# A change to a kernel

A Trainium2 kernel in raw Bass. Each change is traced through the code before it is run; then its result is given, and at the end why.

## The inputs

From the reference program:

~~~python
kernel_name = 'mk_early_fusion_d1_tok_img512_r4_da41ed'
~~~

The reference program's inputs, by name, type and shape:

~~~text
x: float32 [128, 3, 176, 208]
txt: float32 [128, 32, 128]
L0_tok_W: float32 [128, 768]
L0_tok_b: float32 [128]
L0_tok_cls_token: float32 [1, 1, 128]
L0_tok_pos_emb: float32 [1, 144, 1]
L0_attn_We1: float32 [128, 256]
L0_attn_be1: float32 [256]
L0_attn_We2: float32 [256, 128]
L0_attn_be2: float32 [128]
L0_attn_Wk1: float32 [128, 256]
L0_attn_bk1: float32 [256]
L0_attn_Wk2: float32 [256, 128]
L0_attn_bk2: float32 [128]
L0_ffn_Wr: float32 [128, 8]
L0_ffn_W1: float32 [8, 128, 512]
L0_ffn_b1: float32 [8, 512]
L0_ffn_W2: float32 [8, 512, 128]
L0_ffn_b2: float32 [8, 128]
~~~

## The kernel

This version passes the check below. Parts that the changes do not touch are left out, as marked.

~~~python
import concourse.bass as bass
from concourse import mybir
from contextlib import ExitStack
IMGS = 128
PATCHES = 143
TXT = 32
TOK = 1 + PATCHES + TXT
HALF = TOK // 2
D = 128
PK = 6
PAIRS = IMGS // 2
IMG_ROWS1 = 1 + PATCHES - HALF
HID = 256
DA = 64
E = 8
F = 512
FT = F // 128
CAP = 1024
CH = CAP // 128
COLS = 2 * IMGS
BLK = COLS // 128
EPS = 1e-5
GRP = 128 // E
GN = HALF * COLS // GRP
HI_BITS = 14
LO_BITS = 16
TW = HALF + 2
def fusion_program(nc, x, txt, tok_w, tok_b, cls, pos, w_up, b_up, w_e2, b_e2, w_kq, b_kq,
                   wr, w1, b1, w2, b2, ident, upto, after, before, group, rank, number, out):
    f32, bf16, i32, u16 = mybir.dt.float32, mybir.dt.bfloat16, mybir.dt.int32, mybir.dt.uint16
    ALU = mybir.AluOpType
    ACT = mybir.ActivationFunctionType
    AX = mybir.AxisListType
    pair_rows = out.rearrange("(t m) (c p) d -> t p (m c) d", m=2, c=2)
    rows_dram = out.rearrange("i n d -> (i n) d")
    xm_dram = nc.dram_tensor("xm_dram", (IMGS * TOK, D), mybir.dt.float32, kind="Internal").ap()
    xm_pairs = xm_dram.rearrange("(t c p) d -> t p c d", c=4, p=HALF)
    lg_dram = nc.dram_tensor("lg_dram", (E, HALF * COLS), mybir.dt.float32, kind="Internal").ap()
    ctx = ExitStack()
    with ctx:
        def sb(name, shape, dt=f32):
            return ctx.enter_context(nc.sbuf_tensor(name, shape, dt))
        def sem(name):
            return ctx.enter_context(nc.semaphore(name))
# ... lines 45 to 57 left out
        tokw_s = sb("tokw_s", [128, PK, D])
        tokb_s = sb("tokb_s", [D, 1])
        cls_s = sb("cls_s", [D, 1])
        pos_s = sb("pos_s", [HALF, 2])
        wup_s = sb("wup_s", [D, 4, 128])
        bup_s = sb("bup_s", [128, 4])
        we2_s = sb("we2_s", [128, 2, D])
        be2_s = sb("be2_s", [128, D])
        wkq_s = sb("wkq_s", [128, 2, 128])
        bkq_s = sb("bkq_s", [128, 1])
        wr_s = sb("wr_s", [D, E])
        w1_s = sb("w1_s", [D, E, F])
        b1_s = sb("b1_s", [128, E, FT])
        w2_s = sb("w2_s", [128, E, FT, D])
        b2_s = sb("b2_s", [128, E, D])
        xs = sb("xs", [128, 2, PK, 2 * PATCHES])
        hT = sb("hT", [D, 2, 2, TOK])
        h0 = sb("h0", [HALF, 2, 2, 2, D])
        st1 = sb("st1", [HALF, 4, 6])
        mv1 = sb("mv1", [HALF, 4, 2])
        rs1 = sb("rs1", [HALF, 2, 4])
        xn = sb("xn", [HALF, 4, D])
        xnT = sb("xnT", [D, 2 * TOK])
        hid = sb("hid", [128, 4, 2 * TOK])
        kT = sb("kT", [DA, 2 * TOK])
        qT = sb("qT", [DA, 2 * TOK])
        emb = sb("emb", [HALF, 4, D])
        nmax = sb("nmax", [HALF, 4])
        rsum = sb("rsum", [HALF, 4])
        rinv = sb("rinv", [HALF, 4])
        prob = sb("prob", [HALF, 4, TOK])
        probT = sb("probT", [HALF, 2, 2, TOK])
        h1 = sb("h1", [HALF, 2, 4, D])
        st2 = sb("st2", [HALF, 4, 6])
# ... lines 92 to 117 left out
        kbit = sb("kbit", [128, 1])
        cnt = sb("cnt", [128, 1])
        cntg = sb("cntg", [HALF, E])
        shared = sb("shared", [128, 2 * FT * 512])
        scan = shared[0:HALF, 0:E * COLS].rearrange("p (e c) -> p e c", e=E)
        gteq = shared[0:HALF, E * COLS:2 * E * COLS].bitcast(bf16).rearrange("p (w e c) -> p w e c", w=2, e=E)
        gt, eq = gteq[:, 0], gteq[:, 1]
# ... lines 125 to 133 left out
        begun = sb("begun", [128, 2, BLK, CAP], bf16)
        passed = sb("passed", [128, CH, HALF], bf16)
        slot = sb("slot", [128, 2, CH])
        place = sb("place", [128, 2, CH])
        row = sb("row", [128, E, CH], i32)
        g = sb("g", [128, 3, CH, D])
        gT = sb("gT", [D, 2, CH, 128])
        vexp = sb("vexp", [128, E, CH])
        val = sb("val", [128, E, CH])
        act1 = shared[:, :].rearrange("p (k f n) -> p k f n", k=2, f=FT)
        y = lg_y[:, :].rearrange("p (k c d) -> p k c d", k=4, c=4)
        B = [ctx.enter_context(nc.psum_tensor(f"bank{n}", [128, 512], f32)) for n in range(8)]
        s_w = sem("weights_loaded")
        s_w2 = sem("late_weights_loaded")
        s_const = sem("constants_made")
        s_ht0 = sem("class_column_set")
        s_x = [sem("x_loaded_0"), sem("x_loaded_1")]
        s_txt = [sem("txt_loaded_0"), sem("txt_loaded_1")]
        s_proj = sem("proj_done")
        s_hT = sem("hT_ready")
        s_t0 = sem("h_turned")
        s_h0 = sem("h0_ready")
        s_st1 = sem("stats1_ready")
        s_mv1 = sem("meanvar1_ready")
        s_r1 = [sem("variance1_plus_eps"), sem("rstd1_ready")]
        s_xn = sem("xn_ready")
        s_t1 = sem("xn_turned")
        s_xnT = sem("xnT_ready")
        s_up = sem("up_done")
        s_ra = sem("relu_by_act")
        s_rd = sem("relu_by_dve")
        s_kq = sem("kq_done")
        s_k = sem("kT_ready")
        s_q = sem("qT_ready")
        s_em = sem("emb_done")
# ... lines 169 to 185 left out
        s_lg = sem("logits_kept")
# ... lines 187 to 233 left out
        c_yb = sem("y_biased")
        c_y = sem("y_ready")
        c_sc = [sem("rows_added_0"), sem("rows_added_1")]
        NW = 17
        def slot16(t, par):
            return 8 * (t - par) + 16
        def wait(eng, s, value):
            if not isinstance(value, int) or value > 0:
                eng.wait_ge(s, value)
        def steps(eng, step):
            for t in range(-2, 2):
                step(t, t % 2)
            with eng.Fori(2, PAIRS - 3, 2) as i:
                step(i, 0)
                step(i + 1, 1)
            for t in range(PAIRS - 2, PAIRS + 1):
                step(t, t % 2)
        def there(t):
            return not isinstance(t, int) or 0 <= t < PAIRS
        block = ctx.enter_context(nc.Block())
        @block.sync
        def _(sp):
            for dst, src in ((tokw_s, tok_w), (tokb_s, tok_b), (cls_s, cls), (pos_s, pos),
                             (ident_s, ident), (wup_s, w_up), (bup_s, b_up), (we2_s, w_e2),
                             (be2_s, b_e2), (wkq_s, w_kq), (bkq_s, b_kq), (wr_s, wr),
                             (upto_s, upto), (after_s, after), (before_s, before), (group_s, group),
                             (number_s, number)):
                sp.dma_start(dst[:], src).then_inc(s_w, 16)
            def load_x(t, par):
                wait(sp, s_proj, t - 1)
                sp.dma_start(xs[:, par], x[t]).then_inc(s_x[par], 16)
            def load_txt(t, par):
                wait(sp, s_h1, t - 1)
                sp.dma_start(h0[IMG_ROWS1:HALF, par, :, 1, :], txt[t]).then_inc(s_txt[par], 16)
            def store(t, par):
                wait(sp, s_h1, t + 1)
                sp.dma_start(pair_rows[t], h1[:, par]).then_inc(s_out[par], 16)
            for t in range(2):
                load_x(t, t)
                load_txt(t, t)
            for dst, src in ((rank_u, rank), (w1_s, w1), (b1_s, b1), (w2_s, w2), (b2_s, b2)):
                sp.dma_start(dst[:], src).then_inc(s_w2, 16)
            def store_xm(t, par):
                wait(sp, s_xm, t + 1)
                sp.dma_start(xm_pairs[t], xm[:, par]).then_inc(s_xs[par], 16)
            def step(t, par):
                if there(t + 3):
                    load_x(t + 3, 1 - par)
                if there(t - 1):
                    store_xm(t - 1, 1 - par)
                store(t, par)
                if there(t + 2):
                    load_txt(t + 2, par)
            load_x(2, 0)
            for t in range(2):
                step(t, t)
            with sp.Fori(2, PAIRS - 5, 2) as i:
                step(i, 0)
                step(i + 1, 1)
            for t in range(PAIRS - 4, PAIRS):
                step(t, t % 2)
            store_xm(PAIRS - 1, 1)
            sp.wait_ge(s_lg, PAIRS)
            sp.dma_start(lg_dram.rearrange("e (p c) -> p e c", c=COLS), lg[:]).then_inc(b_ls, 16)
            sp.wait_ge(b_ls, 16)
            sp.dma_start(lgs[:], lg_dram.rearrange("e (k n) -> (e k) n", n=GN)).then_inc(b_ll, 16)
        @block.tensor
        def _(pe):
            pe.wait_ge(s_w, 16 * NW)
            pe.wait_ge(s_ht0, 1)
            def project(t, par):
                pe.wait_ge(s_x[par], slot16(t, par))
                wait(pe, s_hT, t - 1)
                wait(pe, s_lg, t - 2)
                for k in range(PK):
                    last = pe.matmul(B[par][:, 0:2 * PATCHES], tokw_s[:, k, :], xs[:, par, k, :],
                                     start=(k == 0), stop=(k == PK - 1))
                last.then_inc(s_proj, 1)
            def turn_h(t, par):
                pe.wait_ge(s_hT, t + 1)
                wait(pe, s_k, t)
                wait(pe, s_q, t)
                for m in range(2):
                    pe.transpose(B[6][0:HALF, (2 * m) * D:(2 * m + 1) * D], hT[:, par, m, 0:HALF],
                                 ident_s[:])
                    last = pe.transpose(B[6][0:IMG_ROWS1, (2 * m + 1) * D:(2 * m + 2) * D],
                                        hT[:, par, m, HALF:HALF + IMG_ROWS1], ident_s[:])
                last.then_inc(s_t0, 1)
            def turn_rows(bank, src, done):
                for c in range(4):
                    last = pe.transpose(bank[:, c * HALF:(c + 1) * HALF], src[:, c, :],
                                        ident_s[0:HALF, 0:HALF])
                last.then_inc(done, 1)
            def up(t):
                pe.wait_ge(s_xnT, t + 1)
                for m in range(4):
                    if m == 0:
                        wait(pe, s_pa, t)
                    if m == 1:
                        wait(pe, s_pd, t)
                    if m == 2:
                        pe.wait_ge(s_ra, 3 * t + 1)
                    if m == 3:
                        pe.wait_ge(s_ra, 3 * t + 2)
                    pe.matmul(B[2 + m % 2][:, 0:2 * TOK], wup_s[:, m, :], xnT[:], start=True,
                              stop=True).then_inc(s_up, 1)
            def keys(t):
                pe.wait_ge(s_ra, 3 * t + 2)
                for m in range(2):
                    last = pe.matmul(B[6][:, 0:2 * TOK], wkq_s[:, m, :], hid[:, m, :],
                                     start=(m == 0), stop=(m == 1))
                last.then_inc(s_kq, 1)
            def embed(t):
                pe.wait_ge(s_ra, 3 * t + 3)
                pe.wait_ge(s_rd, t + 1)
                wait(pe, s_h1, t)
                for c in range(4):
                    for m in range(2):
                        last = pe.matmul(B[7][0:HALF, c * D:(c + 1) * D],
                                         hid[:, 2 + m, c * HALF:(c + 1) * HALF], we2_s[:, m, :],
                                         start=(m == 0), stop=(m == 1))
                last.then_inc(s_em, 1)
            def scores(t, m):
                if m == 0:
                    pe.wait_ge(s_k, t + 1)
                    pe.wait_ge(s_q, t + 1)
                    wait(pe, s_exp, 2 * t - 1)
                if m == 1:
                    wait(pe, s_xmT, t)
                for c in range(2):
                    at = m * TOK + c * HALF
                    last = pe.matmul(B[4 + m][0:HALF, c * TOK:(c + 1) * TOK],
                                     qT[:, at:at + HALF], kT[:, m * TOK:(m + 1) * TOK],
                                     start=True, stop=True)
                last.then_inc(s_sc, 1)
            def turn_xm(t, par):
                pe.wait_ge(s_xm, t + 1)
                turn_rows(B[5], xm[:, par], s_t2)
            def logits(t, par):
                pe.wait_ge(s_xmT, t + 1)
                wait(pe, s_hT, t + 2 if not isinstance(t, int) else min(t + 2, PAIRS))
                wait(pe, s_lg, t - 1)
                for c in range(4):
                    last = pe.matmul(B[1 - par][0:HALF, 384 + c * E:384 + (c + 1) * E],
                                     xmT[:, c * HALF:(c + 1) * HALF], wr_s[:], start=True, stop=True)
                last.then_inc(s_l, 1)
            def turn_prob(t):
                for m in range(2):
                    pe.wait_ge(s_exp, 2 * t + 1 + m)
                    for kh in range(2):
                        for qh in range(2):
                            last = pe.transpose(
                                B[2 + m][0:HALF, kh * TOK + qh * HALF:kh * TOK + (qh + 1) * HALF],
                                prob[:, 2 * m + qh, kh * HALF:(kh + 1) * HALF],
                                ident_s[0:HALF, 0:HALF])
                    last.then_inc(s_ta, 1)
            def attend(t):
                pe.wait_ge(s_emb, t + 1)
                for m in range(2):
                    pe.wait_ge(s_pa if m == 0 else s_pd, t + 1)
                    for qh in range(2):
                        c = 2 * m + qh
                        for kh in range(2):
                            last = pe.matmul(B[7 - 2 * m][0:HALF, qh * D:(qh + 1) * D],
                                             probT[:, m, kh, qh * HALF:(qh + 1) * HALF],
                                             emb[:, 2 * m + kh, :], start=(kh == 0), stop=(kh == 1))
                    last.then_inc(s_o, 1)
            def step(t, par):
                if there(t):
                    up(t)
                    keys(t)
                    embed(t)
                if there(t + 1):
                    turn_h(t + 1, 1 - par)
                if there(t - 1):
                    turn_xm(t - 1, 1 - par)
                if there(t):
                    scores(t, 0)
                if there(t - 1):
                    logits(t - 1, 1 - par)
                if there(t):
                    scores(t, 1)
                if there(t + 2):
                    project(t + 2, par)
                if there(t):
                    turn_prob(t)
                if there(t + 1):
                    pe.wait_ge(s_xn, t + 2)
                    turn_rows(B[6], xn, s_t1)
                if there(t):
                    attend(t)
            steps(pe, step)
            pe.wait_ge(s_const, 2)
            def turn_spread(n):
                pe.wait_ge(b_sp, n)
                pe.transpose(B[n % 2][:, 0:128], spread[:], ident_s[:]).then_inc(b_sT, 1)
# ... lines 430 to 488 left out
            def val_logits(e):
                pe.wait_ge(c_gT, 2 * e + 2)
                for c in range(CH):
                    last = pe.matmul(B[0][:, c:c + 1], gT[:, e % 2, c, :], wr_s[:, e:e + 1],
                                     start=True, stop=True)
                last.then_inc(c_v, 1)
            def expert_up(n):
                e, q = n // 2, n % 2
                for f in range(FT):
                    k = n * FT + f
                    if k >= 4:
                        pe.wait_ge(c_ge, k - 3)
                    pe.matmul(B[2 + k % 4][:, :], w1_s[:, e, f * 128:(f + 1) * 128],
                              gT[:, e % 2, 4 * q:4 * q + 4, :], start=True, stop=True).then_inc(c_up, 1)
            def expert_down(n):
                e = n // 2
                pe.wait_ge(c_ge, FT * (n + 1))
                if n >= 2:
                    pe.wait_ge(c_yb, n - 1)
                for c in range(4):
                    for f in range(FT):
                        last = pe.matmul(B[6 + n % 2][:, c * D:(c + 1) * D],
                                         act1[:, n % 2, f, c * 128:(c + 1) * 128], w2_s[:, e, f, :],
                                         start=(f == 0), stop=(f == FT - 1))
                last.then_inc(c_dn, 1)
# ... lines 514 to 525 left out
            expert_down(2 * E - 1)
        @block.scalar
        def _(act):
            act.wait_ge(s_w, 16 * NW)
            for par in range(2):
                for m in range(2):
                    last = act.copy(hT[:, par, m, 0:1], cls_s[:])
            last.then_inc(s_ht0, 1)
            def keep_hT(t, par):
                act.wait_ge(s_proj, t + 1)
                wait(act, s_t0, t - 1)
                act.activation(hT[:, par, :, 1:1 + PATCHES],
                               B[par][:, 0:2 * PATCHES].rearrange("p (m n) -> p m n", m=2),
                               ACT.Identity, bias=tokb_s[:]).then_inc(s_hT, 1)
            def relus(t):
                for m in range(3):
                    act.wait_ge(s_up, 4 * t + 1 + m)
                    wait(act, s_kq if m < 2 else s_em, t)
                    act.activation(hid[:, m, :], B[2 + m % 2][:, 0:2 * TOK], ACT.Relu,
                                   bias=bup_s[:, m:m + 1]).then_inc(s_ra, 1)
            def keep_k(t):
                act.wait_ge(s_kq, t + 1)
                wait(act, s_sc, 2 * t)
                act.activation(kT[:], B[6][0:DA, 0:2 * TOK], ACT.Identity,
                               bias=bkq_s[0:DA, :]).then_inc(s_k, 1)
            def keep_xmT(t):
                act.wait_ge(s_t2, t + 1)
                wait(act, s_l, t)
                act.copy(xmT[:], B[5][:, 0:2 * TOK]).then_inc(s_xmT, 1)
            def keep_logits(t, par):
                act.wait_ge(s_l, t + 1)
                act.copy(lg[:, :, bass.ds(4 * t, 4)].rearrange("p e c -> p c e"),
                         B[1 - par][0:HALF, 384:384 + 4 * E].rearrange("p (c e) -> p c e", c=4)
                         ).then_inc(s_lg, 1)
            def exps(t):
                for m in range(2):
                    act.wait_ge(s_nm, 2 * t + 1 + m)
                    if m == 0:
                        wait(act, s_ta, 2 * t)
                        wait(act, s_ri, t)
                    for c in range(2):
                        k = 2 * m + c
                        last = act.activation(prob[:, k, :], B[4 + m][0:HALF, c * TOK:(c + 1) * TOK],
                                              ACT.Exp, bias=nmax[:, k:k + 1],
                                              accum_out=rsum[:, k:k + 1])
                    last.then_inc(s_exp, 1)
            def keep_probT(t):
                act.wait_ge(s_ta, 2 * t + 1)
                wait(act, s_o, 2 * t)
                act.copy(probT[:, 0, :, :], B[2][0:HALF, 0:2 * TOK].rearrange("p (k q) -> p k q", k=2)
                         ).then_inc(s_pa, 1)
            def keep_xnT(t):
                act.wait_ge(s_t1, t + 1)
                wait(act, s_up, 4 * t)
                act.copy(xnT[:], B[6][:, 0:2 * TOK]).then_inc(s_xnT, 1)
            def step(t, par):
                if there(t):
                    relus(t)
                    keep_k(t)
                if there(t - 1):
                    keep_xmT(t - 1)
                    keep_logits(t - 1, 1 - par)
                if there(t):
                    exps(t)
                if there(t + 2):
                    keep_hT(t + 2, par)
                if there(t):
                    keep_probT(t)
                if there(t + 1):
                    keep_xnT(t + 1)
            steps(act, step)
            act.wait_ge(b_no, 1)
            act.activation(prs[:], lgs[:], ACT.Exp, bias=ngown[:]).then_inc(b_ps, 1)
            for e in range(E):
# ... lines 600 to 602 left out
            def keep_gT(e):
                if e >= 2:
                    act.wait_ge(c_up, 2 * FT * (e - 1))
                    act.wait_ge(c_v, e - 1)
                for q in range(2):
                    act.wait_ge(c_t, 2 * e + q + 1)
                    act.copy(gT[:, e % 2, 4 * q:4 * q + 4, :], B[q][:].rearrange("p (c n) -> p c n", c=4)
                             ).then_inc(c_gT, 1)
                act.wait_ge(c_v, e + 1)
                act.activation(vexp[:, e, :], B[0][:, 0:CH], ACT.Exp, bias=ngmax[:, e:e + 1]
                               ).then_inc(c_ve, 1)
# ... lines 614 to 626 left out
        def _(dve):
            dve.memset(ones_s[:], 1.0)
            dve.memset(ones_b[:], 1.0)
            dve.memset(half_s[:], -0.5)
            dve.memset(eps_s[:], EPS)
            dve.memset(zero_s[:], 0.0).then_inc(s_const, 1)
            dve.wait_ge(s_w, 16 * NW)
            dve.tensor_copy(upto_b[:], upto_s[:])
            dve.tensor_copy(after_b[:], after_s[:]).then_inc(s_const, 1)
            def relu(t):
                dve.wait_ge(s_up, 4 * t + 4)
                wait(dve, s_em, t)
                dve.tensor_scalar(hid[:, 3, :], B[3][:, 0:2 * TOK], bup_s[:, 3:4], 0.0,
                                  ALU.add, ALU.max).then_inc(s_rd, 1)
            def keep_q(t):
                dve.wait_ge(s_kq, t + 1)
                wait(dve, s_sc, 2 * t)
                dve.tensor_scalar(qT[:], B[6][DA:2 * DA, 0:2 * TOK], bkq_s[DA:2 * DA, :], None,
                                  ALU.add).then_inc(s_q, 1)
            def keep_emb(t):
                dve.wait_ge(s_em, t + 1)
                dve.tensor_tensor(emb[:], B[7][0:HALF, :].rearrange("p (c d) -> p c d", c=4),
                                  be2_s[0:HALF, :].unsqueeze(1).to_broadcast([HALF, 4, D]),
                                  ALU.add).then_inc(s_emb, 1)
            def maxima(t, m):
                dve.wait_ge(s_sc, 2 * t + 1 + m)
                wait(dve, s_exp, 2 * t)
                dve.tensor_reduce(nmax[:, 2 * m:2 * m + 2],
                                  B[4 + m][0:HALF, 0:2 * TOK].rearrange("p (c k) -> p c k", c=2),
                                  AX.X, ALU.max, negate=True).then_inc(s_nm, 1)
            def stats(t, rows, st, mv, ready, s_st, s_mv, used):
                wait(dve, used, t)
                for c in range(4):
                    last = dve.bn_stats(st[:, c, :], rows[:, c, :])
                last.then_inc(s_st, 1)
                dve.wait_ge(s_const, 1)
                dve.wait_ge(s_st, t + 1)
                for c in range(4):
                    last = dve.bn_aggr(mv[:, c, :], st[:, c, :])
                last.then_inc(s_mv, 1)
            def normalise(t, n, rows, mv, rs, outs, s_r, done):
                dve.wait_ge(s_const, 1)
                dve.wait_ge(s_r, t + 1)
                for c in range(n):
                    last = dve.tensor_scalar(outs[:, c, :], rows[:, c, :], mv[:, c, 0:1],
                                             rs[:, 1, c:c + 1], ALU.subtract, ALU.mult)
                last.then_inc(done, 1)
            def normalise_h0(t, par):
                wait(dve, s_t1, t)
                normalise(t, 4, h0[:, par].rearrange("p m c d -> p (m c) d"), mv1, rs1, xn, s_r1[1], s_xn)
            def normalise_h1(t, par):
                wait(dve, s_t2, t - 1)
                wait(dve, s_xs[par], slot16(t - 2, par))
                normalise(t, 4, h1[:, par], mv2, rs2, xm[:, par], s_r2[1], s_xm)
            def keep_h0(t, par):
                dve.wait_ge(s_t0, t + 1)
                turned = B[6][:, :].rearrange("p (m c d) -> p m c d", m=2, c=2)
                dve.tensor_scalar(h0[:, par, :, 0, :], turned[0:HALF, :, 0, :], pos_s[:, 0:1], None,
                                  ALU.add)
                dve.tensor_scalar(h0[0:IMG_ROWS1, par, :, 1, :], turned[0:IMG_ROWS1, :, 1, :],
                                  pos_s[0:IMG_ROWS1, 1:2], None, ALU.add).then_inc(s_h0, 1)
                dve.wait_ge(s_h0, t + 1)
                dve.wait_ge(s_txt[par], slot16(t, par))
                stats(t, h0[:, par].rearrange("p m c d -> p (m c) d"), st1, mv1, s_h0, s_st1, s_mv1,
                      s_xn)
            def keep_probT(t):
                dve.wait_ge(s_ta, 2 * t + 2)
                wait(dve, s_o, 2 * t)
                dve.tensor_copy(probT[:, 1, :, :],
                                B[3][0:HALF, 0:2 * TOK].rearrange("p (k q) -> p k q", k=2)
                                ).then_inc(s_pd, 1)
                dve.reciprocal(rinv[:], rsum[:]).then_inc(s_ri, 1)
            def residual(t, par):
                dve.wait_ge(s_ri, t + 1)
                wait(dve, s_out[par], slot16(t - 2, par))
                wait(dve, s_xm, t - 1)
                for c in range(4):
                    if c % 2 == 0:
                        dve.wait_ge(s_o, 2 * t + 1 + c // 2)
                    last = dve.scalar_tensor_tensor(out=h1[:, par, c, :],
                                                    in0=B[7 - c // 2 * 2][0:HALF, c % 2 * D:(c % 2 + 1) * D],
                                                    scalar=rinv[:, c:c + 1], in1=h0[:, par, c // 2, c % 2, :],
                                                    op0=ALU.mult, op1=ALU.add)
                last.then_inc(s_h1, 1)
                dve.wait_ge(s_h1, t + 1)
                stats(t, h1[:, par], st2, mv2, s_h1, s_st2, s_mv2, s_xm)
            def step(t, par):
                if there(t):
                    relu(t)
                if there(t - 1):
                    normalise_h1(t - 1, 1 - par)
                if there(t):
                    keep_q(t)
                    keep_emb(t)
                if there(t + 1):
                    keep_h0(t + 1, 1 - par)
                if there(t):
                    maxima(t, 0)
                if there(t):
                    maxima(t, 1)
                if there(t + 1):
                    normalise_h0(t + 1, 1 - par)
                if there(t):
                    keep_probT(t)
                    residual(t, par)
            steps(dve, step)
            dve.wait_ge(s_w2, 16 * 5)
            dve.memset(sel[:, :, 0:1], 0.0).then_inc(s_const, 1)
# ... lines 735 to 747 left out
            def start_search(bits):
                dve.memset(kbit[:], 0.0)
                dve.memset(bit[:], float(1 << bits))
                dve.memset(nbit[:], float(1 << (bits - 1)))
                dve.memset(cand[:], float(1 << (bits - 1))).then_inc(b_in, 1)
# ... lines 753 to 843 left out
            def columns_begun(e):
                if e >= 2:
                    dve.wait_ge(b_lo, e - 1)
                for b in range(BLK):
                    last = dve.tensor_scalar(begun[:, e % 2, b, :], rank_u[:], first[:, b, e:e + 1], None,
                                             ALU.is_ge)
                last.then_inc(b_be, 1)
# ... lines 851 to 877 left out
            def values(e):
                dve.wait_ge(c_ve, e + 1)
                dve.tensor_scalar(val[:, e, :], vexp[:, e, :], pinv[:, e:e + 1], None, ALU.mult
                                  ).then_inc(c_va, 1)
# ... lines 882 to 901 left out
        @block.gpsimd
        def _(pool):
            pool.wait_ge(s_const, 1)
            def rstd(t, n, mv, rs, s_r):
                pool.tensor_tensor(rs[:, 0, :], mv[:, :, 1], eps_s[0:rs.shape[0], 0:n], ALU.add).then_inc(s_r[0], 1)
                pool.wait_ge(s_r[0], t + 1)
                pool.tensor_tensor(rs[:, 1, :], rs[:, 0, :], half_s[0:rs.shape[0], 0:n], ALU.pow).then_inc(s_r[1], 1)
            def step(t, par):
                if there(t - 1):
                    pool.wait_ge(s_mv2, t)
                    wait(pool, s_xm, t - 1)
                    rstd(t - 1, 4, mv2, rs2, s_r2)
                if there(t + 1):
                    pool.wait_ge(s_mv1, t + 2)
                    wait(pool, s_xn, t + 1)
                    rstd(t + 1, 4, mv1, rs1, s_r1)
            steps(pool, step)
            for par in range(2):
                pool.wait_ge(s_xs[par], 16 * (PAIRS // 2))
                pool.wait_ge(s_out[par], 16 * (PAIRS // 2))
            def gather(e):
                pool.wait_ge(b_ro, e + 1)
                if e >= 3:
                    pool.wait_ge(c_t, 2 * e - 4)
                for c in range(CH):
                    pool.indirect_dma_start(out=g[:, e % 3, c, :], out_offset=None, in_=xm_dram,
                                            in_offset=bass.IndirectOffsetOnAxis(ap=row[:, e, c:c + 1], axis=0)
                                            ).then_inc(c_g[e % 3], 16)
            def add_rows(n):
                e, q = n // 2, n % 2
                pool.wait_ge(c_y, n + 1)
                if q == 0 and e >= 1:
                    pool.wait_ge(c_sc[(e - 1) % 2], 16 * CH * ((e - 1) // 2 + 1))
                for c in range(4):
                    pool.indirect_dma_start(out=rows_dram, in_=y[:, n % 4, c, :], in_offset=None,
                                            out_offset=bass.IndirectOffsetOnAxis(
                                                ap=row[:, e, 4 * q + c:4 * q + c + 1], axis=0),
                                            compute_op=ALU.add).then_inc(c_sc[e % 2], 16)
            gather(0)
            gather(1)
            for e in range(E):
                if e + 2 < E:
                    gather(e + 2)
                add_rows(2 * e)
                add_rows(2 * e + 1)
            for k in range(2):
                pool.wait_ge(c_sc[k], 16 * CH * (E // 2))
def kernel(x, txt, L0_tok_W, L0_tok_b, L0_tok_cls_token, L0_tok_pos_emb, L0_attn_We1, L0_attn_be1,
# ... lines 950 to 954 left out
    def a(v):
        return np.asarray(v)
    def tiles(v, n):
        return v.reshape((n, 128) + v.shape[1:]).swapaxes(0, 1)
    p = a(x).reshape(PAIRS, 2, 3, 11, 16, 13, 16).transpose(0, 4, 6, 2, 1, 3, 5)
    p = p.reshape(PAIRS, PK, 128, 2 * PATCHES).transpose(0, 2, 1, 3)
    pos = a(L0_tok_pos_emb).reshape(1 + PATCHES)
# ... lines 962 to 970 left out
        "tok_w": tiles(a(L0_tok_W).T, PK),
# ... lines 972 to 996 left out
    args = [nc.dram_tensor(k, v.shape, mybir.dt.from_np(v.dtype), kind="ExternalInput").ap()
            for k, v in ins.items()]
    out = nc.dram_tensor("out", (IMGS, TOK, D), mybir.dt.float32, kind="ExternalOutput").ap()
# ... lines 1000 to 1003 left out
~~~

## The check

Each version is built for the chip and then run in the instruction-level simulator with its race detector on. The run must end, and the outputs must be finite and agree with the reference within bounds. A version can fail by a data race, a semaphore race, a deadlock, NaN or inf, wrong values, a read of memory that it has not written, or a refusal by the build. The simulator fills memory that was never written with NaN and refuses most reads of bytes that still belong to an earlier tile.

## Change 1, to the kernel above

~~~diff
--- before.py
+++ after.py
@@ -28,6 +28,7 @@
 def fusion_program(nc, x, txt, tok_w, tok_b, cls, pos, w_up, b_up, w_e2, b_e2, w_kq, b_kq,
                    wr, w1, b1, w2, b2, ident, upto, after, before, group, rank, number, out):
     f32, bf16, i32, u16 = mybir.dt.float32, mybir.dt.bfloat16, mybir.dt.int32, mybir.dt.uint16
+    f32r = mybir.dt.float32r
     ALU = mybir.AluOpType
     ACT = mybir.ActivationFunctionType
     AX = mybir.AxisListType
@@ -66,26 +67,40 @@
         wkq_s = sb("wkq_s", [128, 2, 128])
         bkq_s = sb("bkq_s", [128, 1])
         wr_s = sb("wr_s", [D, E])
+        tokw_hi = sb("tokw_hi", [128, PK, D], f32r)
+        tokw_lo = sb("tokw_lo", [128, PK, D], f32r)
+        wup_hi = sb("wup_hi", [D, 4, 128], f32r)
+        wup_lo = sb("wup_lo", [D, 4, 128], f32r)
+        we2_hi = sb("we2_hi", [128, 2, D], f32r)
+        we2_lo = sb("we2_lo", [128, 2, D], f32r)
+        wkq_hi = sb("wkq_hi", [128, 2, 128], f32r)
+        wkq_lo = sb("wkq_lo", [128, 2, 128], f32r)
         w1_s = sb("w1_s", [D, E, F])
         b1_s = sb("b1_s", [128, E, FT])
         w2_s = sb("w2_s", [128, E, FT, D])
         b2_s = sb("b2_s", [128, E, D])
         xs = sb("xs", [128, 2, PK, 2 * PATCHES])
-        hT = sb("hT", [D, 2, 2, TOK])
-        h0 = sb("h0", [HALF, 2, 2, 2, D])
+        xs_hi = sb("xs_hi", [128, PK, 2 * PATCHES], f32r)
+        xs_lo = sb("xs_lo", [128, PK, 2 * PATCHES], f32r)
+        shared = sb("shared", [128, 2 * FT * 512])
+        hid = shared[:, 0:8 * TOK].rearrange("p (m n) -> p m n", m=4)
+        hT = shared[:, 8 * TOK:12 * TOK].rearrange("p (k m n) -> p k m n", k=2, m=2)
+        h0 = shared[0:HALF, 12 * TOK:12 * TOK + 8 * D].rearrange("p (k m c d) -> p k m c d", k=2, m=2, c=2)
+        prob = shared[0:HALF, 12 * TOK + 8 * D:16 * TOK + 8 * D].rearrange("p (c k) -> p c k", c=4)
         st1 = sb("st1", [HALF, 4, 6])
         mv1 = sb("mv1", [HALF, 4, 2])
         rs1 = sb("rs1", [HALF, 2, 4])
         xn = sb("xn", [HALF, 4, D])
-        xnT = sb("xnT", [D, 2 * TOK])
-        hid = sb("hid", [128, 4, 2 * TOK])
+        xnT_hi = sb("xnT_hi", [D, 2 * TOK], f32r)
+        xnT_lo = sb("xnT_lo", [D, 2 * TOK], f32r)
+        hid_hi = sb("hid_hi", [128, 4, 2 * TOK], f32r)
+        hid_lo = sb("hid_lo", [128, 4, 2 * TOK], f32r)
         kT = sb("kT", [DA, 2 * TOK])
         qT = sb("qT", [DA, 2 * TOK])
         emb = sb("emb", [HALF, 4, D])
         nmax = sb("nmax", [HALF, 4])
         rsum = sb("rsum", [HALF, 4])
         rinv = sb("rinv", [HALF, 4])
-        prob = sb("prob", [HALF, 4, TOK])
         probT = sb("probT", [HALF, 2, 2, TOK])
         h1 = sb("h1", [HALF, 2, 4, D])
         st2 = sb("st2", [HALF, 4, 6])
@@ -118,7 +133,6 @@
         kbit = sb("kbit", [128, 1])
         cnt = sb("cnt", [128, 1])
         cntg = sb("cntg", [HALF, E])
-        shared = sb("shared", [128, 2 * FT * 512])
         scan = shared[0:HALF, 0:E * COLS].rearrange("p (e c) -> p e c", e=E)
         gteq = shared[0:HALF, E * COLS:2 * E * COLS].bitcast(bf16).rearrange("p (w e c) -> p w e c", w=2, e=E)
         gt, eq = gteq[:, 0], gteq[:, 1]
@@ -136,8 +150,8 @@
         slot = sb("slot", [128, 2, CH])
         place = sb("place", [128, 2, CH])
         row = sb("row", [128, E, CH], i32)
-        g = sb("g", [128, 3, CH, D])
-        gT = sb("gT", [D, 2, CH, 128])
+        g = xs[:].rearrange("p s k n -> p (s k n)")[:, 0:3 * CH * D].rearrange("p (e c d) -> p e c d", e=3, c=CH)
+        gT = begun[:].rearrange("p k b n -> p (k b n)").bitcast(f32).rearrange("p (k c n) -> p k c n", k=2, c=CH)
         vexp = sb("vexp", [128, E, CH])
         val = sb("val", [128, E, CH])
         act1 = shared[:, :].rearrange("p (k f n) -> p k f n", k=2, f=FT)
@@ -146,9 +160,15 @@
         s_w = sem("weights_loaded")
         s_w2 = sem("late_weights_loaded")
         s_const = sem("constants_made")
+        s_wt = sem("patch_weights_loaded")
+        s_wh = sem("weights_rounded")
+        s_wl = sem("weights_split")
         s_ht0 = sem("class_column_set")
         s_x = [sem("x_loaded_0"), sem("x_loaded_1")]
         s_txt = [sem("txt_loaded_0"), sem("txt_loaded_1")]
+        s_xh = sem("x_halves_rounded")
+        s_xl = sem("x_halves_split")
+        s_pj = sem("proj_first_half_done")
         s_proj = sem("proj_done")
         s_hT = sem("hT_ready")
         s_t0 = sem("h_turned")
@@ -158,10 +178,12 @@
         s_r1 = [sem("variance1_plus_eps"), sem("rstd1_ready")]
         s_xn = sem("xn_ready")
         s_t1 = sem("xn_turned")
-        s_xnT = sem("xnT_ready")
+        s_xnT = sem("xnT_rounded")
+        s_xnl = sem("xnT_split")
         s_up = sem("up_done")
         s_ra = sem("relu_by_act")
-        s_rd = sem("relu_by_dve")
+        s_rh = sem("hid_rounded")
+        s_rl = sem("hid_split")
         s_kq = sem("kq_done")
         s_k = sem("kT_ready")
         s_q = sem("qT_ready")
@@ -234,7 +256,7 @@
         c_yb = sem("y_biased")
         c_y = sem("y_ready")
         c_sc = [sem("rows_added_0"), sem("rows_added_1")]
-        NW = 17
+        NW = 16
         def slot16(t, par):
             return 8 * (t - par) + 16
         def wait(eng, s, value):
@@ -243,25 +265,32 @@
         def steps(eng, step):
             for t in range(-2, 2):
                 step(t, t % 2)
-            with eng.Fori(2, PAIRS - 3, 2) as i:
+            with eng.Fori(2, PAIRS - 5, 2) as i:
                 step(i, 0)
                 step(i + 1, 1)
-            for t in range(PAIRS - 2, PAIRS + 1):
+            for t in range(PAIRS - 4, PAIRS + 1):
                 step(t, t % 2)
         def there(t):
             return not isinstance(t, int) or 0 <= t < PAIRS
+        def product(pe, to, w_hi, w_lo, x_hi, x_lo, start, stop):
+            pe.matmul(to, w_lo, x_hi, start=start, stop=False)
+            pe.matmul(to, w_hi, x_hi, start=False, stop=False)
+            return pe.matmul(to, w_hi, x_lo, start=False, stop=stop)
         block = ctx.enter_context(nc.Block())
         @block.sync
         def _(sp):
-            for dst, src in ((tokw_s, tok_w), (tokb_s, tok_b), (cls_s, cls), (pos_s, pos),
+            def load_x(t, par):
+                wait(sp, s_xl, 2 * t - 2)
+                sp.dma_start(xs[:, par], x[t]).then_inc(s_x[par], 16)
+            sp.dma_start(tokw_s[:], tok_w).then_inc(s_wt, 16)
+            load_x(0, 0)
+            load_x(1, 1)
+            for dst, src in ((tokb_s, tok_b), (cls_s, cls), (pos_s, pos),
                              (ident_s, ident), (wup_s, w_up), (bup_s, b_up), (we2_s, w_e2),
                              (be2_s, b_e2), (wkq_s, w_kq), (bkq_s, b_kq), (wr_s, wr),
                              (upto_s, upto), (after_s, after), (before_s, before), (group_s, group),
                              (number_s, number)):
                 sp.dma_start(dst[:], src).then_inc(s_w, 16)
-            def load_x(t, par):
-                wait(sp, s_proj, t - 1)
-                sp.dma_start(xs[:, par], x[t]).then_inc(s_x[par], 16)
             def load_txt(t, par):
                 wait(sp, s_h1, t - 1)
                 sp.dma_start(h0[IMG_ROWS1:HALF, par, :, 1, :], txt[t]).then_inc(s_txt[par], 16)
@@ -269,7 +298,6 @@
                 wait(sp, s_h1, t + 1)
                 sp.dma_start(pair_rows[t], h1[:, par]).then_inc(s_out[par], 16)
             for t in range(2):
-                load_x(t, t)
                 load_txt(t, t)
             for dst, src in ((rank_u, rank), (w1_s, w1), (b1_s, b1), (w2_s, w2), (b2_s, b2)):
                 sp.dma_start(dst[:], src).then_inc(s_w2, 16)
@@ -277,14 +305,15 @@
                 wait(sp, s_xm, t + 1)
                 sp.dma_start(xm_pairs[t], xm[:, par]).then_inc(s_xs[par], 16)
             def step(t, par):
-                if there(t + 3):
-                    load_x(t + 3, 1 - par)
+                if there(t + 4):
+                    load_x(t + 4, par)
                 if there(t - 1):
                     store_xm(t - 1, 1 - par)
                 store(t, par)
                 if there(t + 2):
                     load_txt(t + 2, par)
             load_x(2, 0)
+            load_x(3, 1)
             for t in range(2):
                 step(t, t)
             with sp.Fori(2, PAIRS - 5, 2) as i:
@@ -299,20 +328,24 @@
             sp.dma_start(lgs[:], lg_dram.rearrange("e (k n) -> (e k) n", n=GN)).then_inc(b_ll, 16)
         @block.tensor
         def _(pe):
-            pe.wait_ge(s_w, 16 * NW)
-            pe.wait_ge(s_ht0, 1)
-            def project(t, par):
-                pe.wait_ge(s_x[par], slot16(t, par))
-                wait(pe, s_hT, t - 1)
-                wait(pe, s_lg, t - 2)
-                for k in range(PK):
-                    last = pe.matmul(B[par][:, 0:2 * PATCHES], tokw_s[:, k, :], xs[:, par, k, :],
-                                     start=(k == 0), stop=(k == PK - 1))
-                last.then_inc(s_proj, 1)
+            pe.wait_ge(s_wl, 1)
+            def project(t, par, half):
+                pe.wait_ge(s_xl, 2 * t + 1 + half)
+                if half == 0:
+                    wait(pe, s_hT, t - 1)
+                    wait(pe, s_lg, t - 3)
+                for k in range(3 * half, 3 * half + 3):
+                    last = product(pe, B[par][:, 0:2 * PATCHES], tokw_hi[:, k, :], tokw_lo[:, k, :],
+                                   xs_hi[:, k, :], xs_lo[:, k, :], k == 0, k == PK - 1)
+                last.then_inc(s_proj if half else s_pj, 1)
             def turn_h(t, par):
                 pe.wait_ge(s_hT, t + 1)
                 wait(pe, s_k, t)
                 wait(pe, s_q, t)
+                if isinstance(t, int) and t == 0:
+                    pe.wait_ge(s_w, 16 * NW)
+                    pe.wait_ge(s_wl, 2)
+                    pe.wait_ge(s_ht0, 1)
                 for m in range(2):
                     pe.transpose(B[6][0:HALF, (2 * m) * D:(2 * m + 1) * D], hT[:, par, m, 0:HALF],
                                  ident_s[:])
@@ -325,33 +358,33 @@
                                         ident_s[0:HALF, 0:HALF])
                 last.then_inc(done, 1)
             def up(t):
-                pe.wait_ge(s_xnT, t + 1)
+                pe.wait_ge(s_xnl, t + 1)
                 for m in range(4):
                     if m == 0:
                         wait(pe, s_pa, t)
                     if m == 1:
                         wait(pe, s_pd, t)
                     if m == 2:
-                        pe.wait_ge(s_ra, 3 * t + 1)
+                        pe.wait_ge(s_ra, 4 * t + 1)
                     if m == 3:
-                        pe.wait_ge(s_ra, 3 * t + 2)
-                    pe.matmul(B[2 + m % 2][:, 0:2 * TOK], wup_s[:, m, :], xnT[:], start=True,
-                              stop=True).then_inc(s_up, 1)
+                        pe.wait_ge(s_ra, 4 * t + 2)
+                    product(pe, B[2 + m % 2][:, 0:2 * TOK], wup_hi[:, m, :], wup_lo[:, m, :], xnT_hi[:],
+                            xnT_lo[:], True, True).then_inc(s_up, 1)
             def keys(t):
-                pe.wait_ge(s_ra, 3 * t + 2)
                 for m in range(2):
-                    last = pe.matmul(B[6][:, 0:2 * TOK], wkq_s[:, m, :], hid[:, m, :],
-                                     start=(m == 0), stop=(m == 1))
+                    pe.wait_ge(s_rl, 4 * t + 1 + m)
+                    last = product(pe, B[6][:, 0:2 * TOK], wkq_hi[:, m, :], wkq_lo[:, m, :],
+                                   hid_hi[:, m, :], hid_lo[:, m, :], m == 0, m == 1)
                 last.then_inc(s_kq, 1)
             def embed(t):
-                pe.wait_ge(s_ra, 3 * t + 3)
-                pe.wait_ge(s_rd, t + 1)
+                pe.wait_ge(s_rl, 4 * t + 4)
                 wait(pe, s_h1, t)
                 for c in range(4):
                     for m in range(2):
-                        last = pe.matmul(B[7][0:HALF, c * D:(c + 1) * D],
-                                         hid[:, 2 + m, c * HALF:(c + 1) * HALF], we2_s[:, m, :],
-                                         start=(m == 0), stop=(m == 1))
+                        rows = slice(c * HALF, (c + 1) * HALF)
+                        last = product(pe, B[7][0:HALF, c * D:(c + 1) * D],
+                                       hid_hi[:, 2 + m, rows], hid_lo[:, 2 + m, rows],
+                                       we2_hi[:, m, :], we2_lo[:, m, :], m == 0, m == 1)
                 last.then_inc(s_em, 1)
             def scores(t, m):
                 if m == 0:
@@ -371,10 +404,10 @@
                 turn_rows(B[5], xm[:, par], s_t2)
             def logits(t, par):
                 pe.wait_ge(s_xmT, t + 1)
-                wait(pe, s_hT, t + 2 if not isinstance(t, int) else min(t + 2, PAIRS))
+                wait(pe, s_hT, t + 3 if not isinstance(t, int) else min(t + 3, PAIRS))
                 wait(pe, s_lg, t - 1)
                 for c in range(4):
-                    last = pe.matmul(B[1 - par][0:HALF, 384 + c * E:384 + (c + 1) * E],
+                    last = pe.matmul(B[par][0:HALF, 384 + c * E:384 + (c + 1) * E],
                                      xmT[:, c * HALF:(c + 1) * HALF], wr_s[:], start=True, stop=True)
                 last.then_inc(s_l, 1)
             def turn_prob(t):
@@ -401,20 +434,23 @@
             def step(t, par):
                 if there(t):
                     up(t)
+                if there(t - 1):
+                    turn_xm(t - 1, 1 - par)
+                if there(t):
                     keys(t)
-                    embed(t)
+                if there(t + 2):
+                    project(t + 2, par, 0)
+                if there(t):
+                    scores(t, 0)
                 if there(t + 1):
                     turn_h(t + 1, 1 - par)
-                if there(t - 1):
-                    turn_xm(t - 1, 1 - par)
-                if there(t):
-                    scores(t, 0)
+                if there(t):
+                    scores(t, 1)
+                    embed(t)
                 if there(t - 1):
                     logits(t - 1, 1 - par)
-                if there(t):
-                    scores(t, 1)
                 if there(t + 2):
-                    project(t + 2, par)
+                    project(t + 2, par, 1)
                 if there(t):
                     turn_prob(t)
                 if there(t + 1):
@@ -526,6 +562,13 @@
             expert_down(2 * E - 1)
         @block.scalar
         def _(act):
+            def round_x(t, par, half):
+                act.wait_ge(s_x[par], slot16(t, par))
+                wait(act, s_proj if half else s_pj, t)
+                part = slice(3 * half, 3 * half + 3)
+                act.copy(xs_hi[:, part, :], xs[:, par, part, :]).then_inc(s_xh, 1)
+            round_x(0, 0, 0)
+            round_x(0, 0, 1)
             act.wait_ge(s_w, 16 * NW)
             for par in range(2):
                 for m in range(2):
@@ -538,9 +581,9 @@
                                B[par][:, 0:2 * PATCHES].rearrange("p (m n) -> p m n", m=2),
                                ACT.Identity, bias=tokb_s[:]).then_inc(s_hT, 1)
             def relus(t):
-                for m in range(3):
+                for m in range(4):
                     act.wait_ge(s_up, 4 * t + 1 + m)
-                    wait(act, s_kq if m < 2 else s_em, t)
+                    wait(act, s_rl, 4 * t - 3 + m)
                     act.activation(hid[:, m, :], B[2 + m % 2][:, 0:2 * TOK], ACT.Relu,
                                    bias=bup_s[:, m:m + 1]).then_inc(s_ra, 1)
             def keep_k(t):
@@ -555,7 +598,7 @@
             def keep_logits(t, par):
                 act.wait_ge(s_l, t + 1)
                 act.copy(lg[:, :, bass.ds(4 * t, 4)].rearrange("p e c -> p c e"),
-                         B[1 - par][0:HALF, 384:384 + 4 * E].rearrange("p (c e) -> p c e", c=4)
+                         B[par][0:HALF, 384:384 + 4 * E].rearrange("p (c e) -> p c e", c=4)
                          ).then_inc(s_lg, 1)
             def exps(t):
                 for m in range(2):
@@ -577,22 +620,27 @@
             def keep_xnT(t):
                 act.wait_ge(s_t1, t + 1)
                 wait(act, s_up, 4 * t)
-                act.copy(xnT[:], B[6][:, 0:2 * TOK]).then_inc(s_xnT, 1)
+                act.copy(xnT_hi[:], B[6][:, 0:2 * TOK]).then_inc(s_xnT, 1)
             def step(t, par):
                 if there(t):
                     relus(t)
                     keep_k(t)
                 if there(t - 1):
                     keep_xmT(t - 1)
+                if there(t + 3):
+                    round_x(t + 3, 1 - par, 0)
+                if there(t):
+                    exps(t)
+                if there(t - 1):
                     keep_logits(t - 1, 1 - par)
-                if there(t):
-                    exps(t)
                 if there(t + 2):
                     keep_hT(t + 2, par)
                 if there(t):
                     keep_probT(t)
                 if there(t + 1):
                     keep_xnT(t + 1)
+                if there(t + 3):
+                    round_x(t + 3, 1 - par, 1)
             steps(act, step)
             act.wait_ge(b_no, 1)
             act.activation(prs[:], lgs[:], ACT.Exp, bias=ngown[:]).then_inc(b_ps, 1)
@@ -630,14 +678,29 @@
             dve.memset(half_s[:], -0.5)
             dve.memset(eps_s[:], EPS)
             dve.memset(zero_s[:], 0.0).then_inc(s_const, 1)
+            dve.wait_ge(s_wt, 16)
+            dve.tensor_copy(tokw_hi[:], tokw_s[:]).then_inc(s_wh, 1)
+            dve.wait_ge(s_wh, 1)
+            dve.tensor_tensor(tokw_lo[:], tokw_s[:], tokw_hi[:].bitcast(f32), ALU.subtract).then_inc(s_wl, 1)
             dve.wait_ge(s_w, 16 * NW)
+            split = ((wup_s, wup_hi, wup_lo), (wkq_s, wkq_hi, wkq_lo), (we2_s, we2_hi, we2_lo))
+            for w, w_hi, w_lo in split:
+                last = dve.tensor_copy(w_hi[:], w[:])
+            last.then_inc(s_wh, 1)
+            dve.wait_ge(s_wh, 2)
+            for w, w_hi, w_lo in split:
+                last = dve.tensor_tensor(w_lo[:], w[:], w_hi[:].bitcast(f32), ALU.subtract)
+            last.then_inc(s_wl, 1)
             dve.tensor_copy(upto_b[:], upto_s[:])
             dve.tensor_copy(after_b[:], after_s[:]).then_inc(s_const, 1)
-            def relu(t):
-                dve.wait_ge(s_up, 4 * t + 4)
-                wait(dve, s_em, t)
-                dve.tensor_scalar(hid[:, 3, :], B[3][:, 0:2 * TOK], bup_s[:, 3:4], 0.0,
-                                  ALU.add, ALU.max).then_inc(s_rd, 1)
+            def round_hid(t, m):
+                dve.wait_ge(s_ra, 4 * t + 1 + m)
+                wait(dve, s_kq if m < 2 else s_em, t)
+                dve.tensor_copy(hid_hi[:, m, :], hid[:, m, :]).then_inc(s_rh, 1)
+            def split_xnT(t):
+                dve.wait_ge(s_xnT, t + 1)
+                dve.tensor_tensor(xnT_lo[:], B[6][:, 0:2 * TOK], xnT_hi[:].bitcast(f32),
+                                  ALU.subtract).then_inc(s_xnl, 1)
             def keep_q(t):
                 dve.wait_ge(s_kq, t + 1)
                 wait(dve, s_sc, 2 * t)
@@ -712,22 +775,27 @@
                 stats(t, h1[:, par], st2, mv2, s_h1, s_st2, s_mv2, s_xm)
             def step(t, par):
                 if there(t):
-                    relu(t)
+                    round_hid(t, 0)
+                    round_hid(t, 1)
                 if there(t - 1):
                     normalise_h1(t - 1, 1 - par)
                 if there(t):
+                    round_hid(t, 2)
+                    round_hid(t, 3)
                     keep_q(t)
+                    maxima(t, 0)
+                if there(t + 1):
+                    keep_h0(t + 1, 1 - par)
+                if there(t):
+                    maxima(t, 1)
                     keep_emb(t)
                 if there(t + 1):
-                    keep_h0(t + 1, 1 - par)
-                if there(t):
-                    maxima(t, 0)
-                if there(t):
-                    maxima(t, 1)
+                    normalise_h0(t + 1, 1 - par)
+                if there(t):
+                    keep_probT(t)
                 if there(t + 1):
-                    normalise_h0(t + 1, 1 - par)
-                if there(t):
-                    keep_probT(t)
+                    split_xnT(t + 1)
+                if there(t):
                     residual(t, par)
             steps(dve, step)
             dve.wait_ge(s_w2, 16 * 5)
@@ -902,6 +970,16 @@
         @block.gpsimd
         def _(pool):
             pool.wait_ge(s_const, 1)
+            def split_x(t, par, half):
+                pool.wait_ge(s_xh, 2 * t + 1 + half)
+                part = slice(3 * half, 3 * half + 3)
+                pool.tensor_tensor(xs_lo[:, part, :], xs[:, par, part, :], xs_hi[:, part, :].bitcast(f32),
+                                   ALU.subtract).then_inc(s_xl, 1)
+            def split_hid(t):
+                for m in range(4):
+                    pool.wait_ge(s_rh, 4 * t + 1 + m)
+                    pool.tensor_tensor(hid_lo[:, m, :], hid[:, m, :], hid_hi[:, m, :].bitcast(f32),
+                                       ALU.subtract).then_inc(s_rl, 1)
             def rstd(t, n, mv, rs, s_r):
                 pool.tensor_tensor(rs[:, 0, :], mv[:, :, 1], eps_s[0:rs.shape[0], 0:n], ALU.add).then_inc(s_r[0], 1)
                 pool.wait_ge(s_r[0], t + 1)
@@ -911,10 +989,18 @@
                     pool.wait_ge(s_mv2, t)
                     wait(pool, s_xm, t - 1)
                     rstd(t - 1, 4, mv2, rs2, s_r2)
+                if there(t):
+                    split_hid(t)
+                if there(t + 3):
+                    split_x(t + 3, 1 - par, 0)
                 if there(t + 1):
                     pool.wait_ge(s_mv1, t + 2)
                     wait(pool, s_xn, t + 1)
                     rstd(t + 1, 4, mv1, rs1, s_r1)
+                if there(t + 3):
+                    split_x(t + 3, 1 - par, 1)
+            split_x(0, 0, 0)
+            split_x(0, 0, 1)
             steps(pool, step)
             for par in range(2):
                 pool.wait_ge(s_xs[par], 16 * (PAIRS // 2))
~~~

### Trace

1. Hunks in order:
- Name `f32r`.
- New hi/lo buffers for `tokw`, `wup`, `we2`, `wkq`, `xs`, `xnT`, `hid`. `shared` is declared earlier, and `hid`, `hT`, `h0`, `prob` become views of it.
- `g` becomes a view of `xs`; `gT` becomes a view of `begun`.
- Semaphores `s_wt, s_wh, s_wl, s_xh, s_xl, s_pj, s_xnl, s_rh, s_rl`; `s_rd` goes.
- `NW` 16; `steps` loop bound; `product` with three matmuls.
- sync: `load_x` waits on `s_xl` and runs 4 ahead.
- tensor: `project` in halves, `logits` to `B[par]`, new waits and order.
- scalar: `round_x`, four relus, `xnT_hi`.
- vector: weight split, `round_hid`, `split_xnT`, new order.
- gpsimd: `split_x`, `split_hid`.

2. Counts. The list for `s_w` now holds tokb, cls, pos, ident, wup, bup, we2, be2, wkq, bkq, wr, upto, after, before, group, number: 16, equal to `NW`. The loop was `Fori(2, 61, 2)` followed by 62, so its last `i` was 60. Now `Fori(2, 59, 2)` ends at `i` = 58 with step 59, and the tail begins at 60. Inside it t+3 reaches 62 and, for sync, t+4 reaches 63. Both exist.

3. Shapes of the views. TOK = 176, and `shared` has 4096 floats. `hid` is 0..1408, `hT` 1408..2112, `h0` 2112..3136, `prob` 3136..3840, all disjoint. `g` needs 3072 of the 3432 floats of `xs`. `gT` needs 2048 floats, and `begun` has 4096 bf16, the same 8192 bytes. All fit.

4. Space. Added: 6144 + 4096 + 2048 + 2048 + 13728 + 1408 + 11264 = 40736 bytes. Removed: `hT` 2816, `h0` 4096, `hid` 5632, `prob` 2816, `g` 12288, `gT` 8192 = 35840. The growth is 4896 bytes per partition. The printed buffers of the passing kernel come to roughly 130 to 150 KB against about 208 KiB usable. The total cannot be formed because declarations are left out.

5. Do `scan` and `gteq` overwrite live views of `shared`? The last DVE loop work is `residual(63)`, which waits for `s_o`. PE issues `attend(63)` after `turn_prob(63)` (last `prob` read), and after `embed(63)`, which waited `s_rl` 256, the last `hid` read by Pool. `hT` was read by `turn_h(63)`, earlier on PE. `h0` is read by DVE itself, which then waits `s_h1`. These reads precede later DVE writes.

6. Does a gather into `g` meet readers of `xs`? The last readers are `round_x(63)` and `split_x(63)`. The `s_xl` count of 128 gates `project(63, 1)`, then `s_proj`, `hT`, and at length the logits, from which `b_ro` follows. Ordered.

7. Does `keep_gT(0)` write `gT` over a `begun` that is still needed? `begun` is written by `columns_begun(e)` for eight experts, and its PE reader is left out. ACT's `for e in range(E)` loop before `def keep_gT` has its body left out. The deciding lines are not printed, so no fault follows from printed lines.

8. Opening trips. sync loads x0 and x1 with no positive wait. ACT rounds x0: `s_xh` = 2. Pool splits: `s_xl` = 2. PE at step -2 needs `s_wl` 1, then `s_xl` 1 and 2; `s_pj` = 1, `s_proj` = 1. `load_x(2)` waits `s_xl` 2 and `load_x(3)` waits 4. Four comes from `split_x(1)` at Pool step -2, with ACT `round_x(1,1,0)` waiting `s_pj` 1 and `round_x(1,1,1)` waiting `s_proj` 1. All weight DMAs are issued before `load_x(2)`, so ACT's `s_w` wait is met.

9. Step -1. PE: project(1, half 0), `turn_h(0)` with `s_w` 256, `s_wl` 2, `s_ht0` 1, project(1, half 1), then the `xn` turn. ACT: `round_x(2,0,0)` needs `s_x[0]` 32 and `s_pj` 2, both available; `keep_hT(1)`; `keep_xnT(0)`; `round_x(2,0,1)`. Pool: half-0 split, rstd(0), then the half-1 split waiting `s_xh` 6. ACT gives the sixth only after `keep_xnT(0)`, which needs Pool's rstd(0). Pool places rstd before that split, so there is no cycle.

10. Halves buffers. Refill of `xs_hi` half 0 for t waits `s_pj` t, the preceding project. `xs_lo` is rewritten after `s_xh`, hence behind the same wait. `load_x(t)` waits `s_xl` 2t-2, the second split of t-2, and each split follows its round. For t = 4 the value is 6, which is `split_x(2)` complete.

11. `hid` chain at t = 10. relu m = 3 waits `s_rl` 40, Pool's read of hid 3 at t = 9. DVE's round waits `s_ra` 44 and `s_em` 10. Embed(9) had waited `s_rl` 40, so old hi and lo are both finished with. `keys(10)` waits `s_rl` 41 and 42, `embed` 44. B[2] and B[3] are rewritten by `up` after `s_ra` 41 and 42. ACT issues all its relus before the exps that release `turn_prob`, covering those reads too.

12. The turned `xn` in B[6] now has a second reader: `split_xnT` reads it after `s_xnT`, and `up` waits `s_xnl` t+1 before `keys` writes B[6]. ACT and DVE therefore do not read the turned `xn` together. `turn_h(t+1)` waits `s_k` and `s_q`, placed after `keys(t)` on PE; the values t+1 match.

13. B[0]/B[1]. The PSUM page of the Trainium skill states that a first matmul clears bits over its whole bank in the written quadrants. Does logits, standing between the two project halves, break the open sum? At step 10, `project(12)` accumulates in B[0], while `logits(9, 1)` writes B[1]. The banks differ. `logits(9)` waits `s_hT` 12, so hT(11) has left B[1]. `project(13,1,0)` waits `s_lg` 10, which is logits(9) kept. `keep_logits` reads B[par] likewise. The last, `logits(63)`, waits min(66, 64) = 64.

14. Circular wait in a middle step t = 10? ACT stands at `round_x(13)` half 0 before exps, needing `s_pj` 13. PE gives it at `project(12)` half 0, before `scores(10,0)`, needing `s_xl` 25 from Pool step 9. DVE needs scores(10,1), which needs `s_xmT` 10; ACT gives it before `round_x`. `turn_xm(9)` needs `s_xm` 10, given by DVE after hid rounds 0 and 1, which depend only on `up`. `split_xnT(11)` needs ACT `keep_xnT(11)`, which needs PE's `xn` turn, issued before `attend`; residual follows. Pool's rstd(11) follows `split_x(13)` half 0, which ACT releases before exps. No cycle.

15. B[5]. `turn_xm(9)` follows residual(9) through `s_xm`; `scores(10,1)` waits `s_xmT` 10; `attend(10)` follows both exps. B[7]: `embed` waits `s_h1` t, and `keep_emb` precedes `attend` by `s_emb`. Ordered.

16. Operands. Every f32r matmul operand is written through an f32r name by ACT, DVE or Pool; Pool touches only SBUF. DVE `split_xnT` has one PSUM input. Outputs stay within one bank (286, 352 or 128 columns). Each group starts at `w_lo` by `x_hi` and stops at the last product. The omitted lo·lo term is small beside fp32 rounding, if f32r keeps about half the mantissa. The Trainium skill does not say its width. Selection of rows by logits is the sensitive consumer.

17. Weighing. All printed semaphore values and bank uses close. The riskiest new access is `gT` over `begun`, which the printed lines do not close. Next come space and f32r accuracy. The forecast is a pass.

Verdict before the run: it passes the check (chance of passing: 81 in 100).

### Result

The version passed the check.

## Why change 1 passed

A near version deadlocked:

~~~text
DeadlockException: Deadlock detected!
simulate(): machine quiescent with 25 timeline(s) still parked — deadlock:
  core 0 I-2138: parked on SemWait { wait: SyncWait { sync_type: semaphore, id: 113, ant_name: Some("proj_first_half_done"), wait_mode: sem_ge_imm, wait_value: Some(4), wait_reg: None }, receive_overhead_ns: 8 }
  core 0 I-2819: parked on SemWait { wait: SyncWait { sync_type: semaphore, id: 135, ant_name: Some("scores_done"), wait_mode: sem_ge_imm, wait_value: Some(3), wait_reg: None }, receive_overhead_ns: 11 }
[cut]
~~~

From that version to this one:

~~~diff
--- before.py
+++ after.py
@@ -334,5 +334,5 @@
                 if half == 0:
                     wait(pe, s_hT, t - 1)
-                    wait(pe, s_lg, t - 2)
+                    wait(pe, s_lg, t - 3)
                 for k in range(3 * half, 3 * half + 3):
                     last = product(pe, B[par][:, 0:2 * PATCHES], tokw_hi[:, k, :], tokw_lo[:, k, :],
@@ -405,8 +405,8 @@
             def logits(t, par):
                 pe.wait_ge(s_xmT, t + 1)
-                wait(pe, s_hT, t + 2 if not isinstance(t, int) else min(t + 2, PAIRS))
+                wait(pe, s_hT, t + 3 if not isinstance(t, int) else min(t + 3, PAIRS))
                 wait(pe, s_lg, t - 1)
                 for c in range(4):
-                    last = pe.matmul(B[1 - par][0:HALF, 384 + c * E:384 + (c + 1) * E],
+                    last = pe.matmul(B[par][0:HALF, 384 + c * E:384 + (c + 1) * E],
                                      xmT[:, c * HALF:(c + 1) * HALF], wr_s[:], start=True, stop=True)
                 last.then_inc(s_l, 1)
@@ -599,5 +599,5 @@
                 act.wait_ge(s_l, t + 1)
                 act.copy(lg[:, :, bass.ds(4 * t, 4)].rearrange("p e c -> p c e"),
-                         B[1 - par][0:HALF, 384:384 + 4 * E].rearrange("p (c e) -> p c e", c=4)
+                         B[par][0:HALF, 384:384 + 4 * E].rearrange("p (c e) -> p c e", c=4)
                          ).then_inc(s_lg, 1)
             def exps(t):
~~~

In PE `step(t)`, `project(t + 2, par, 0)` now stands before `logits(t - 1, 1 - par)`. Code order decides: a queue must not wait for what it issues later.

The near version had `wait(pe, s_lg, t - 2)`. At step 1, `project(3, 1, 0)` needed `s_lg` 1, which comes only after `logits(0, 0)`, later in that step. The message fits. The wait for `proj_first_half_done` 4 is likely ACT's `round_x(4, 0, 0)`; the wait for `scores_done` 3 is likely DVE's `maxima(1, 0)`, since `scores(1, 0)` also follows the projection. PE's own park is not in the printed part.

With `t - 3`, step 1 needs `s_lg` 0, so no wait is emitted. At step 10, `project(12)` needs 9, supplied by `logits(8)` of step 9.

The smaller count is safe because logits moved to `B[par]`. `logits(9, 1)` uses bank 1 while `project(12)` is open in bank 0. Its `s_hT` 12 shows that project(11) has been copied out, and `project(13)` waits `s_lg` 10. With `B[1 - par]`, logits(9) would have started inside project(12)'s open group; by the PSUM page of the Trainium skill, its first matmul would clear that group's bits in the written quadrants. That mixture is not run.

On a chip. No chip run of this version is shown, and a pass in the simulator leaves that open.

The trace in hindsight. The forecast was right. Step 13 decided most of it: banks, `s_hT` 12, `s_lg` 10 and 64 all recount correctly. Step 14 sought cycles but gave `project(12)` only "needing `s_xl` 25"; it omitted `s_lg` 9, the wait behind the near deadlock.

Step 14 is also false in "depend only on `up`": rounds 0 and 1 at t = 10 wait `s_ra` 41 and 42 and `s_kq` 10, and `s_xm` 10 needs Pool's `rstd(9)` too. These come earlier, so no cycle appears. Step 5 errs in calling `residual(63)` the last DVE loop work: `steps` runs to t = 64, where DVE still does `normalise_h1(63)`. That call reads `h1` and writes `xm`, not the views of `shared`, so the step's conclusion stands.

Steps 4, 6 and 7 rested partly on left-out lines; step 16 guessed the f32r width. The pass settles space, the `gT` overlay and accuracy for this check's inputs. Step 17 named `gT` riskiest; the near run shows the logits wait was the tighter place.

To carry over. When a matmul group is moved ahead of another on PE, recount each wait in it against increments that come only after what its own queue issues later. If the count is lowered, recheck which bank the two groups share.
